# Final residual and layer-norm stage: work moved between the Pool and Vector engines, shorter normalisation arithmetic, Vector loop over the last column units rescheduled

A Trainium2 kernel in raw Bass, reviewed for correctness before it was run.

## The reference

~~~python
import numpy as np
import jax
import jax.numpy as jnp
def _softmax(x, axis=-1):
    return jax.nn.softmax(x, axis=axis)
def _gelu(x):
    return jax.nn.gelu(x, approximate=True)
def _silu(x):
    return jax.nn.silu(x)
def _sigmoid(x):
    return jax.nn.sigmoid(x)
def _layernorm(x, axis=-1, eps=1e-05):
    m = jnp.mean(x, axis=axis, keepdims=True)
    v = jnp.var(x, axis=axis, keepdims=True)
    return (x - m) / jnp.sqrt(v + eps)
def _scatter_add(tgt, idx, src, axis=0):
    return tgt.at[idx].add(src)
def _segment_sum(src, seg, n):
    return jax.ops.segment_sum(src, seg, n)
kernel_name = 'mk_adj_resnorm_d1_adj_r2_2c1de7'
def setup_inputs(seed: int=0):
    np.random.seed(seed)
    _w = jnp.asarray
    def _rec_inputs():
        import jax
        import jax.numpy as jnp
        _gk = jax.random.key(seed)
        x = -0.000929 + 1 * jax.random.normal(jax.random.fold_in(_gk, 1), (8192, 128), jnp.float32)
        _a = jax.random.bernoulli(jax.random.fold_in(_gk, 2), 0.000244141, (8192, 8192))
        _a = jnp.logical_or(_a, jnp.eye(8192, dtype=bool))
        _af = _a.astype(jnp.float32)
        _af = _af * jax.random.uniform(jax.random.fold_in(_gk, 3), (8192, 8192), jnp.float32, 0.05, 1)
        adj = _af
        return (x, adj)
    x, adj = _rec_inputs()
    def _L0_gnn_setup():
        import jax, jax.numpy as jnp
        import numpy as np
        N = 4096
        F_IN = 128
        F_OUT = 128
        key = jax.random.key(seed)
        k1, k2, k3, k4 = jax.random.split(key, 4)
        x = jax.random.normal(k1, (N, F_IN), dtype=jnp.float32)
        adjacency = jax.random.uniform(k2, (N, N), dtype=jnp.float32)
        W = jax.random.normal(k3, (F_OUT, F_IN), dtype=jnp.float32) * (1.0 / np.sqrt(F_IN))
        b = jax.random.normal(k4, (F_OUT,), dtype=jnp.float32) * 0.01
        return {'x': x, 'adjacency': adjacency, 'W': W, 'b': b}
    _L0_gnn_all = _L0_gnn_setup()
    _L0_gnn_in = {k: v for k, v in _L0_gnn_all.items() if k in ('W', 'b')}
    del _L0_gnn_all
    return {'x': x, 'adj': adj, 'L0_gnn_W': _L0_gnn_in['W'], 'L0_gnn_b': _L0_gnn_in['b']}
def reference(x, adj, L0_gnn_W, L0_gnn_b):
    import jax
    import jax.numpy as jnp
    def _L0_gnn_ref(x, adjacency, W, b):
        import jax, jax.numpy as jnp
        import numpy as np
        N = 4096
        F_IN = 128
        F_OUT = 128
        a_hat = adjacency + jnp.eye(adjacency.shape[0], dtype=adjacency.dtype)
        dinv = jnp.sum(a_hat, axis=1) ** (-0.5)
        a_norm = dinv[:, None] * a_hat * dinv[None, :]
        support = x @ W.T + b
        return a_norm @ support
    x = _layernorm(x + _L0_gnn_ref(x, adj, L0_gnn_W, L0_gnn_b), axis=-1)
    return x
_drawn_inputs = setup_inputs
def setup_inputs(seed=0):
    import zlib
    import numpy as np
    out = dict(_drawn_inputs(seed))
    spreads = {}
    factors = {'L0_gnn_b': 6.437}
    for name, (base, spread) in spreads.items():
        noise = np.random.default_rng([zlib.crc32(name.encode()), seed]).standard_normal(out[name].shape)
        drawn = base * np.exp(spread * noise) if base else spread * noise
        out[name] = jnp.asarray(drawn.astype(out[name].dtype))
    for name, factor in factors.items():
        out[name] = (out[name] * factor).astype(out[name].dtype)
    return out
~~~

## The kernel before

This version passed the check below.

~~~python
from contextlib import ExitStack
import concourse.bass as bass
from concourse import mybir
F32 = mybir.dt.float32
F32R = mybir.dt.float32r
BF16 = mybir.dt.bfloat16
ALU = mybir.AluOpType
ACT = mybir.ActivationFunctionType
AX_X = mybir.AxisListType.X
P = 128
T = 4
CH = T * P
U = 4
RING = U
RRING = 4
KEEP = 1
FIN = 4
V_LD = 2
V_R = 1
AHEAD = 2
R_FIRST = 2
EPS = 1e-5
def runs(first, end):
    trips = max(end - first, 0) // U
    looped = trips if trips > 1 else 0
    return ([(first, looped)] if looped else []) + [(k, 0) for k in range(first + looped * U, end)]
def each(eng, spans, body):
    for base, trips in spans:
        if trips:
            with eng.Fori(0, trips) as q:
                for i in range(base, base + U):
                    body(i, q)
        else:
            body(base, 0)
def resnorm_gnn(nc, x, adj, W, b, out):
    N, F = x.shape
    G = N // CH
    assert F == P and tuple(adj.shape) == (N, N) and N % CH == 0 and G > 2 * U
    LAST = G - 1
    def unit_row(g):
        return g * g
    def unit_d(g):
        return g * g + g
    def unit_c(g):
        return g * g + g + 1
    def l_before(g):
        return g * (g - 1) // 2
    def summed_before(g):
        return g * (g + 1) // 2
    def r_ringed(g):
        return max(G - 1 - g - KEEP, 0)
    def r_kept(g):
        return min(G - 1 - g, KEEP)
    def r_ringed_before(g):
        return sum(r_ringed(h) for h in range(g))
    def r_shared_before(g):
        return sum(r_ringed(h) + r_kept(h) for h in range(1, g))
    def c_kept(g):
        return min(g, KEEP)
    def ring_row(g):
        return g * g - sum(c_kept(h) for h in range(g))
    def ring_c(g):
        return ring_row(g) + g + 1
    def ring_unit(r):
        g = max(h for h in range(G) if ring_row(h) <= r)
        k = r - ring_row(g)
        return g, k, unit_row(g) + k + (c_kept(g) if k > g else 0)
    def c_row(g, i, q):
        return g - 1 - i if i < c_kept(g) and isinstance(q, int) else q * U + (i - KEEP)
    x_g = x.rearrange("(g t p) f -> g p t f", p=P, t=T)
    out_g = out.rearrange("(g t p) f -> g p t f", p=P, t=T)
    def group(ap, g):
        return ap[g] if isinstance(g, int) else ap[bass.ds(g, 1)].rearrange("a p t f -> (a p) t f")
    def chunk(g, c):
        return adj[bass.ds(g * CH, CH), bass.ds(c * CH, CH)].rearrange("(t p) c -> p t c", p=P)
    with ExitStack() as ctx:
        def sb(name, shape, dtype=F32):
            return ctx.enter_context(nc.sbuf_tensor(name, shape, dtype))
        def sem(name):
            return ctx.enter_context(nc.semaphore(name))
        def bank(name, n):
            return ctx.enter_context(nc.psum_tensor(name, [P, n, CH], F32))
        ring = sb("ring", [P, RING, T, CH])
        r_ring = sb("r_ring", [P, RRING, T, CH])
        support = sb("support", [P, G, T, F])
        y_acc = sb("y_acc", [P, LAST, CH])
        a_hi = sb("a_hi", [P, T, CH], F32R)
        a_lo = sb("a_lo", [P, T, CH], F32R)
        l_hi = sb("l_hi", [P, 2, T, F], F32R)
        l_lo = sb("l_lo", [P, 2, T, F], F32R)
        d_hi = sb("d_hi", [P, T, F], F32R)
        d_lo = sb("d_lo", [P, T, F], F32R)
        unused_r = sb("unused_r", [P, T - V_R, CH], BF16)
        unused_ld = sb("unused_ld", [P, T - V_LD, CH], BF16)
        part = sb("part", [P, 2, T, G])
        row_sum = sb("row_sum", [P, 2, T])
        deg = sb("deg", [P, G, T])
        dinv = sb("dinv", [P, G, T])
        neg_half = sb("neg_half", [P, T])
        ident = sb("ident", [P, P])
        w_rows = sb("w_rows", [P, F])
        w_t = sb("w_t", [P, F])
        bias = sb("bias", [P, F])
        x_rows = sb("x_rows", [P, FIN, T, F])
        flip = sb("flip", [P, 2, CH])
        kept = [sb(f"kept{d}", [P, d + 1, T, CH]) for d in range(1, KEEP + 1)]
        z = sb("z", [P, 2, T, F])
        stats = sb("stats", [P, 2, T, 6])
        halves = sb("halves", [P, FIN, 3, T])
        diff_sq = sb("diff_sq", [P, T])
        diff_var = sb("diff_var", [P, T])
        half_var = sb("half_var", [P, T])
        var_eps = sb("var_eps", [P, T])
        neg_mean = sb("neg_mean", [P, T])
        rstd = sb("rstd", [P, FIN, T])
        shift = sb("shift", [P, FIN, T])
        ps_t = bank("ps_t", T)
        ps_row = bank("ps_row", 1)
        ps_col = bank("ps_col", 2)
        ps_fin = bank("ps_fin", 1)
        const_in = sem("const_in")
        x_in = [sem(f"x_in{k}") for k in range(FIN)]
        ring_in = [sem(f"ring_in{k}") for k in range(RING)]
        r_in = [sem(f"r_in{k}") for k in range(RRING)]
        kept_in = [[sem(f"kept{d}_in{k}") for k in range(d + 1)] for d in range(1, KEEP + 1)]
        stored = [sem(f"stored{k}") for k in range(FIN)]
        zeroed = sem("zeroed")
        const_set = sem("const_set")
        wt_done = sem("wt_done")
        wt_copied = sem("wt_copied")
        xt_done = sem("xt_done")
        xt_copied = sem("xt_copied")
        sup_done = sem("sup_done")
        sup_copied = sem("sup_copied")
        trans_done = sem("trans_done")
        hi_done = sem("hi_done")
        lo_done = sem("lo_done")
        mm_done = sem("mm_done")
        ld_sum_v = sem("ld_sum_v")
        ld_sum_a = sem("ld_sum_a")
        r0_sum = sem("r0_sum")
        r_sum_v = sem("r_sum_v")
        r_sum_a = sem("r_sum_a")
        row_summed = sem("row_summed")
        deg_ready = sem("deg_ready")
        dinv_ready = sem("dinv_ready")
        ds_ready = sem("ds_ready")
        d_hi_ready = sem("d_hi_ready")
        d_lo_ready = sem("d_lo_ready")
        l_hi_ready = sem("l_hi_ready")
        l_lo_ready = sem("l_lo_ready")
        row_saved = sem("row_saved")
        col_added = sem("col_added")
        y_turned = sem("y_turned")
        y_read = sem("y_read")
        pool_step = sem("pool_step")
        z_scaled = sem("z_scaled")
        z_ready = sem("z_ready")
        stats_step = sem("stats_step")
        stats_ready = sem("stats_ready")
        scale_ready = sem("scale_ready")
        normed = sem("normed")
        block = ctx.enter_context(nc.Block())
        def early(g):
            return g <= LAST and r_ringed(g) + r_kept(g) + AHEAD > g - 1
        def r_with_c(g):
            return min(g - 1, r_ringed(g) + r_kept(g)) if g > 1 else R_FIRST
        def r_after_l(g):
            return min(r_with_c(g) + g, r_ringed(g) + r_kept(g))
        def total_first(g):
            return not early(g) or r_with_c(g) + g - 1 >= r_ringed(g) + r_kept(g)
        def rest_of_r(eng, g, ringed, with_kept):
            first = r_after_l(g)
            peeled = min(max(first, RRING), max(r_ringed(g), first))
            each(eng, [(k, 0) for k in range(first, min(peeled, r_ringed(g)))] + runs(peeled, r_ringed(g)), ringed)
            for m in range(max(first, r_ringed(g)), r_ringed(g) + r_kept(g)):
                with_kept(m - r_ringed(g) + 1)
        def ld_with_c(g, k):
            return [n for n in range(AHEAD) if max(g - AHEAD + n, 0) == k]
        def fin_row(i, q):
            return LAST if (isinstance(q, int) and i == 0) else c_row(LAST, i - 1, q)
        def ring_at(s0, i):
            return (s0 + i) % RING
        def ring_landed(eng, s0, i, q):
            eng.wait_ge(ring_in[ring_at(s0, i)], (q + ((s0 + i) // RING + 1)) * 16)
        def r_landed(eng, n0, i, q):
            eng.wait_ge(r_in[(n0 + i) % RRING], (q * (U // RRING) + ((n0 + i) // RRING + 1)) * 16)
        def kept_at(g, d):
            n = g % (d + 1)
            return kept[d - 1][:, n], kept_in[d - 1][n], (g // (d + 1) + 1) * 16
        @block.sync
        def _(sp):
            def load_ring(g, c, r0, i, q):
                if r0 + i >= RING:
                    h, k, last = ring_unit(r0 + i - RING)
                    if k <= h:
                        sp.wait_ge(ld_sum_v, q * U + (summed_before(h) + k + 1))
                        sp.wait_ge(ld_sum_a, q * U + (summed_before(h) + k + 1))
                    elif not isinstance(q, int):
                        sp.wait_ge(ld_sum_v, summed_before(h + 1))
                    sp.wait_ge(trans_done, (q * U + (last + 1)) * T)
                slot = ring_at(r0, i)
                sp.dma_start(ring[:, slot], chunk(g, c)).then_inc(ring_in[slot], 16)
            def load_ld(g):
                return lambda i, q: load_ring(g, q * U + i, ring_row(g), i, q)
            def load_c(g):
                def body(i, q):
                    if i >= c_kept(g):
                        load_ring(c_row(g, i, q), g, ring_c(g) - c_kept(g), i, q)
                return body
            def load_r(g):
                def body(i, q):
                    n0 = r_ringed_before(g)
                    if n0 + i >= RRING:
                        n = n0 + i - RRING
                        h = max(h for h in range(G) if r_ringed(h) and r_ringed_before(h) <= n)
                        count = (r_shared_before(h) if h else 0) + n - r_ringed_before(h) + 1
                        if h == 0:
                            sp.wait_ge(r0_sum, q * U + count)
                        else:
                            sp.wait_ge(r_sum_v, q * U + count)
                            sp.wait_ge(r_sum_a, q * U + count)
                    slot = (n0 + i) % RRING
                    sp.dma_start(r_ring[:, slot], chunk(g, q * U + (i + g + 1 + KEEP))).then_inc(r_in[slot], 16)
                return body
            def load_kept(g, d):
                to, landed, _ = kept_at(g, d)
                if g >= d + 1:
                    sp.wait_ge(trans_done, (unit_c(g - 1) + d) * T)
                sp.dma_start(to, chunk(g, g + d)).then_inc(landed, 16)
            sp.dma_start(w_rows[:], W).then_inc(const_in, 16)
            sp.dma_start(bias[:], b.rearrange("(a f) -> a f", a=1).to_broadcast([P, F])).then_inc(const_in, 16)
            load_ld(0)(0, 0)
            each(sp, [(k, 0) for k in range(RRING)] + runs(RRING, r_ringed(0)), load_r(0))
            for d in range(1, KEEP + 1):
                load_kept(0, d)
            def load_r_or_kept(g, m):
                if m < r_ringed(g):
                    load_r(g)(m, 0)
                elif m < r_ringed(g) + r_kept(g):
                    load_kept(g, m - r_ringed(g) + 1)
            for m in range(R_FIRST):
                load_r(1)(m, 0)
            for g in range(G):
                if g > 0 and early(g):
                    for k in range(g):
                        if k + AHEAD <= g:
                            load_ld(g)(k + AHEAD, 0)
                        load_r_or_kept(g, r_with_c(g) + k)
                    rest_of_r(sp, g, load_r(g), lambda d: load_kept(g, d))
                elif g > 0:
                    each(sp, [(k, 0) for k in range(1, min(g, RING))] + runs(RING, g), load_ld(g))
                    load_ld(g)(g, 0)
                if early(g + 1):
                    for k in range(g):
                        load_c(g)(k, 0)
                        if k < r_with_c(g + 1):
                            load_r_or_kept(g + 1, k)
                    for k in range(AHEAD):
                        load_ld(g + 1)(k, 0)
                elif g < LAST:
                    both = r_ringed(g + 1)
                    peeled = min(both, KEEP + RING)
                    each(sp, [(k, 0) for k in range(peeled)] + runs(peeled, both),
                         lambda i, q: (load_c(g)(i, q), load_r(g + 1)(i, q)))
                    hidden = g - AHEAD - KEEP
                    peeled = max(both, min(hidden, KEEP + RING))
                    each(sp, [(k, 0) for k in range(both, peeled)] + runs(peeled, hidden), load_c(g))
                    for d in range(1, r_kept(g + 1) + 1):
                        load_kept(g + 1, d)
                    for k in range(hidden, g):
                        load_c(g)(k, 0)
                    load_ld(g + 1)(0, 0)
                else:
                    each(sp, [(k, 0) for k in range(KEEP + RING)] + runs(KEEP + RING, g), load_c(g))
        @block.gpsimd
        def _(pool):
            nc.gpsimd.memset(ident[:], 0.0).then_inc(zeroed, 1)
            nc.gpsimd.memset(neg_half[:], -0.5).then_inc(const_set, 1)
            pool.wait_ge(zeroed, 1)
            nc.gpsimd.affine_select(out=ident[:], in_=ident[:], compare_op=ALU.not_equal, fill=1.0, base=0,
                                    pattern=[[-1, P]], channel_multiplier=1).then_inc(const_set, 1)
            pool.wait_ge(const_set, 2)
            for g in range(G):
                def stage_lo(i, q):
                    slot = (l_before(g) + i) % 2
                    pool.wait_ge(l_hi_ready, q * U + (l_before(g) + i + 1))
                    nc.gpsimd.tensor_tensor(l_lo[:, slot],
                                            support[:, bass.ds(q * U + i, 1)].rearrange("p a t f -> p (a t) f"),
                                            l_hi[:, slot].bitcast(F32), ALU.subtract).then_inc(l_lo_ready, 1)
                each(pool, runs(0, g), stage_lo)
                pool.wait_ge(deg_ready, g + 1)
                nc.gpsimd.tensor_tensor(dinv[:, g], deg[:, g], neg_half[:], ALU.pow).then_inc(dinv_ready, 1)
                pool.wait_ge(dinv_ready, g + 1)
                if g == 0:
                    pool.wait_ge(sup_copied, G)
                nc.gpsimd.tensor_tensor(support[:, g], support[:, g],
                                        dinv[:, g].unsqueeze(2).to_broadcast([P, T, F]), ALU.mult)\
                  .then_inc(ds_ready, 1)
            def add_x(e):
                slot = e % FIN
                pool.wait_ge(y_read, e + 1)
                nc.gpsimd.tensor_tensor(z[:, e % 2], z[:, e % 2],
                                        dinv[:, fin_row(e, 0)].unsqueeze(2).to_broadcast([P, T, F]),
                                        ALU.mult).then_inc(z_scaled, 1)
                pool.wait_ge(z_scaled, e + 1)
                pool.wait_ge(x_in[slot], ((G + e) // FIN + 1) * 16)
                nc.gpsimd.tensor_tensor(x_rows[:, slot], z[:, e % 2], x_rows[:, slot], ALU.add).then_inc(z_ready, 1)
            def scale(e):
                slot = e % FIN
                pool.wait_ge(stats_ready, e + 1)
                if e >= FIN:
                    pool.wait_ge(normed, e - FIN + 1)
                if e >= 1:
                    pool.wait_ge(scale_ready, e)
                nc.gpsimd.tensor_scalar(neg_mean[:], halves[:, slot, 0], -0.5, None, ALU.mult).then_inc(pool_step, 1)
                nc.gpsimd.tensor_scalar(half_var[:], halves[:, slot, 2], 1.0 / F, EPS, ALU.mult, ALU.add)\
                  .then_inc(pool_step, 1)
                nc.gpsimd.tensor_tensor(diff_sq[:], halves[:, slot, 1], halves[:, slot, 1], ALU.mult)\
                  .then_inc(pool_step, 1)
                pool.wait_ge(pool_step, 6 * e + 3)
                nc.gpsimd.tensor_scalar(diff_var[:], diff_sq[:], 0.25, None, ALU.mult).then_inc(pool_step, 1)
                pool.wait_ge(pool_step, 6 * e + 4)
                nc.gpsimd.tensor_tensor(var_eps[:], diff_var[:], half_var[:], ALU.add).then_inc(pool_step, 1)
                pool.wait_ge(pool_step, 6 * e + 5)
                nc.gpsimd.tensor_tensor(rstd[:, slot], var_eps[:], neg_half[:], ALU.pow).then_inc(pool_step, 1)
                pool.wait_ge(pool_step, 6 * e + 6)
                nc.gpsimd.tensor_tensor(shift[:, slot], neg_mean[:], rstd[:, slot], ALU.mult).then_inc(scale_ready, 1)
            for e in range(G):
                add_x(e)
                if e >= 1:
                    scale(e - 1)
            scale(G - 1)
        @block.scalar
        def _(act):
            def load_x(k, slot):
                act.dma_start(x_rows[:, slot], group(x_g, k)).then_inc(x_in[slot], 16)
            for k in range(FIN):
                load_x(k, k)
            act.wait_ge(wt_done, 1)
            nc.scalar.copy(w_t[:], ps_fin[:, 0, 0:F]).then_inc(wt_copied, 1)
            def copy_x(i, q, more):
                act.wait_ge(xt_done, q * U + i + 1)
                if i >= 2:
                    act.wait_ge(sup_done, q * U + (i - 1))
                nc.scalar.copy(flip[:, i % 2], ps_t[:, i % 2]).then_inc(xt_copied, 1)
                if more:
                    load_x(q * U + (i + FIN), i % FIN)
            def part_at(g, c, t):
                return part[:, g % 2, t, bass.ds(c, 1)]
            def sum_share(chunk_in, g, c, first, unused, summed, before, landed):
                def step(t):
                    if t == first:
                        if not isinstance(before, int) or before > 0:
                            act.wait_ge(summed, before)
                        landed()
                    done = nc.scalar.activation(unused[:, t - first], chunk_in[:, t], ACT.Copy,
                                                accum_out=part_at(g, c, t))
                    if t == T - 1:
                        done.then_inc(summed, 1)
                return [lambda t=t: step(t) for t in range(first, T)]
            def sum_ld(g, i, q):
                return sum_share(ring[:, ring_at(ring_row(g), i)], g, q * U + i, V_LD, unused_ld, ld_sum_a,
                                 q * U + (summed_before(g) + i), lambda: ring_landed(act, ring_row(g), i, q))
            def sum_r(g, i, q):
                n0 = r_ringed_before(g)
                return sum_share(r_ring[:, (n0 + i) % RRING], g, q * U + (i + g + 1 + KEEP), V_R, unused_r, r_sum_a,
                                 q * U + (r_shared_before(g) + i), lambda: r_landed(act, n0, i, q))
            def sum_kept(g, d):
                at, landed, value = kept_at(g, d)
                return sum_share(at, g, g + d, V_R, unused_r, r_sum_a, r_shared_before(g) + r_ringed(g) + d - 1,
                                 lambda: act.wait_ge(landed, value))
            each(act, [(0, 0), (1, 0)], lambda i, q: copy_x(i, q, True))
            for step in sum_ld(0, 0, 0):
                step()
            each(act, runs(2, G - FIN), lambda i, q: copy_x(i, q, True))
            for k in range(G - FIN, G):
                copy_x(k, 0, False)
            def stage_hi(g, i, q):
                if i + l_before(g) >= 2:
                    last = (unit_row(g) + i - 1) if i >= 2 else unit_d(g - 1)
                    act.wait_ge(mm_done, (q * U + last) * T)
                if i == 0:
                    act.wait_ge(ds_ready, g)
                nc.scalar.copy(l_hi[:, (l_before(g) + i) % 2],
                               support[:, bass.ds(q * U + i, 1)].rearrange("p a t f -> p (a t) f"))\
                  .then_inc(l_hi_ready, 1)
            def evac(s0, i, q, j):
                act.wait_ge(trans_done, (q * U + (s0 + i)) * T + (j + 1))
                if s0 + i >= 1:
                    act.wait_ge(mm_done, (q * U + (s0 + i - 1)) * T + (j + 1))
                nc.scalar.copy(a_hi[:, j], ps_t[:, j]).then_inc(hi_done, 1)
            def unit(s0, i, q, more=True, steps=()):
                steps = list(steps)
                for n, j in enumerate((2, 3, 0, 1)):
                    if n < 2 or more:
                        evac(s0, i + n // 2, q, j)
                    if n < len(steps) and steps[n]:
                        steps[n]()
                for step in steps[T:]:
                    step()
            def unit_l(g):
                def body(i, q):
                    unit(unit_row(g), i, q, True, [lambda: stage_hi(g, i + 1, q), *sum_ld(g, i + AHEAD, q)])
                return body
            def split_ds(g):
                act.wait_ge(ds_ready, g + 1)
                if g > 0:
                    act.wait_ge(mm_done, unit_row(g) * T)
                nc.scalar.copy(d_hi[:], support[:, g]).then_inc(d_hi_ready, 1)
            def sum_r_or_kept(g, m):
                if m < r_ringed(g):
                    return sum_r(g, m, 0)
                return sum_kept(g, m - r_ringed(g) + 1) if m < r_ringed(g) + r_kept(g) else []
            def run(steps):
                for step in steps:
                    step()
            evac(0, 0, 0, 0)
            evac(0, 0, 0, 1)
            for m in range(R_FIRST):
                run(sum_r(1, m, 0))
            for g in range(G):
                if g > 0 and early(g):
                    for k in range(g):
                        steps = [lambda: stage_hi(g, k + 1, 0)] if k + 1 < g else []
                        if k + AHEAD <= g:
                            steps += sum_ld(g, k + AHEAD, 0)
                        steps += sum_r_or_kept(g, r_with_c(g) + k)
                        if k == g - 1 and total_first(g):
                            steps = [None, None, lambda: split_ds(g)]
                        unit(unit_row(g), k, 0, True, steps)
                    rest_of_r(act, g, lambda i, q: run(sum_r(g, i, q)), lambda d: run(sum_kept(g, d)))
                elif g > 0:
                    each(act, runs(0, g - 1), unit_l(g))
                    unit(unit_row(g), g - 1, 0, True, [None, None, lambda: split_ds(g)])
                if not total_first(g):
                    split_ds(g)
                unit(unit_d(g), 0, 0)
                act.wait_ge(mm_done, (unit_d(g) + 1) * T)
                nc.scalar.copy(y_acc[:, g] if g < LAST else flip[:, 0], ps_row[:, 0]).then_inc(row_saved, 1)
                if g < LAST:
                    stage_hi(g + 1, 0, 0)
                if early(g + 1):
                    for k in range(g):
                        steps = sum_r_or_kept(g + 1, k) if k < r_with_c(g + 1) else []
                        for n in ld_with_c(g, k):
                            steps += sum_ld(g + 1, n, 0)
                        unit(unit_c(g), k, 0, True, steps)
                    if g == 0:
                        run(sum_ld(1, 0, 0) + sum_ld(1, 1, 0))
                elif g < LAST:
                    both = r_ringed(g + 1)
                    each(act, [(k, 0) for k in range(min(both, KEEP))] + runs(KEEP, both),
                         lambda i, q: unit(unit_c(g), i, q, True, sum_r(g + 1, i, q)))
                    hidden = g - AHEAD - KEEP
                    each(act, [(k, 0) for k in range(both, min(hidden, KEEP))] + runs(max(both, KEEP), hidden),
                         lambda i, q: unit(unit_c(g), i, q))
                    for n in range(KEEP):
                        steps = sum_kept(g + 1, n + 1) if n < r_kept(g + 1) else []
                        unit(unit_c(g), hidden + n, 0, True, steps)
                    for n in range(AHEAD):
                        unit(unit_c(g), hidden + KEEP + n, 0, True, sum_ld(g + 1, n, 0))
            def load_res(i, q):
                slot = i % FIN
                act.dma_start(x_rows[:, slot], group(x_g, fin_row(i, q))).then_inc(x_in[slot], 16)
            def norm(i, q, more):
                slot = i % FIN
                act.wait_ge(scale_ready, q * U + i + 1)
                for t in range(T):
                    done = nc.scalar.activation(x_rows[:, slot, t], x_rows[:, slot, t], ACT.Identity,
                                                bias=shift[:, slot, t:t + 1], scale=rstd[:, slot, t:t + 1])
                done.then_inc(normed, 1)
                if more:
                    act.wait_ge(stored[(i - 1) % FIN], (q + (i - 1) // FIN + 1) * 16)
                    load_res(i + FIN - 1, q)
                act.wait_ge(normed, q * U + i + 1)
                act.dma_start(group(out_g, fin_row(i, q)), x_rows[:, slot]).then_inc(stored[slot], 16)
            for e in range(FIN):
                load_res(e, 0)
            s0 = unit_c(LAST)
            LAG = 3
            peeled = LAG + 1 + KEEP
            for k in range(peeled):
                unit(s0, k, 0)
                if k >= LAG:
                    norm(k - LAG, 0, k > LAG)
            each(act, runs(peeled, LAST - 1),
                 lambda i, q: (unit(s0, i, q), norm(i - LAG, q, True)))
            unit(s0, LAST - 1, 0, False)
            for e in range(LAST - 1 - LAG, G):
                norm(e, 0, e + FIN - 1 < G)
            for k in range(FIN):
                act.wait_ge(stored[k], G // FIN * 16)
        @block.vector
        def _(dve):
            def sum_ld(g, i, q):
                ring_landed(dve, ring_row(g), i, q)
                nc.vector.tensor_reduce(part[:, g % 2, 0:V_LD, bass.ds(q * U + i, 1)].rearrange("p t a -> p (t a)"),
                                        ring[:, ring_at(ring_row(g), i), 0:V_LD], AX_X, ALU.add).then_inc(ld_sum_v, 1)
            def sum_r(g):
                def body(i, q):
                    n0 = r_ringed_before(g)
                    r_landed(dve, n0, i, q)
                    share = V_R if g else T
                    nc.vector.tensor_reduce(
                        part[:, g % 2, 0:share, bass.ds(q * U + (i + g + 1 + KEEP), 1)].rearrange("p t a -> p (t a)"),
                        r_ring[:, (n0 + i) % RRING, 0:share], AX_X, ALU.add).then_inc(r_sum_v if g else r0_sum, 1)
                return body
            def sum_kept(g, d):
                at, landed, value = kept_at(g, d)
                dve.wait_ge(landed, value)
                share = V_R if g else T
                nc.vector.tensor_reduce(part[:, g % 2, 0:share, g + d], at[:, 0:share], AX_X, ALU.add)\
                  .then_inc(r_sum_v if g else r0_sum, 1)
            def lo(s0, i, q, j):
                dve.wait_ge(hi_done, (q * U + (s0 + i)) * T + (j + 1))
                nc.vector.tensor_tensor(a_lo[:, j], ps_t[:, j], a_hi[:, j].bitcast(F32), ALU.subtract)\
                  .then_inc(lo_done, 1)
            def unit(s0, i, q, more=True, after_2=None, after_0=None):
                lo(s0, i, q, 2)
                if after_2:
                    after_2()
                lo(s0, i, q, 3)
                if more:
                    lo(s0, i + 1, q, 0)
                    if after_0:
                        after_0()
                    lo(s0, i + 1, q, 1)
            def unit_l(g):
                def body(i, q):
                    unit(unit_row(g), i, q, True, lambda: sum_ld(g, i + AHEAD, q))
                return body
            def total(g):
                dve.wait_ge(ld_sum_v, summed_before(g + 1))
                dve.wait_ge(ld_sum_a, summed_before(g + 1))
                if g == 0:
                    dve.wait_ge(r0_sum, r_ringed(0) + r_kept(0))
                else:
                    dve.wait_ge(r_sum_v, r_shared_before(g + 1))
                    dve.wait_ge(r_sum_a, r_shared_before(g + 1))
                nc.vector.tensor_reduce(row_sum[:, g % 2], part[:, g % 2], AX_X, ALU.add).then_inc(row_summed, 1)
                dve.wait_ge(row_summed, g + 1)
                nc.vector.tensor_scalar(deg[:, g], row_sum[:, g % 2], 1.0, None, ALU.add).then_inc(deg_ready, 1)
            def split_ds(g):
                dve.wait_ge(d_hi_ready, g + 1)
                nc.vector.tensor_tensor(d_lo[:], support[:, g], d_hi[:].bitcast(F32), ALU.subtract)\
                  .then_inc(d_lo_ready, 1)
            def add_c(g):
                def body(i, q):
                    n = l_before(g) + i
                    dve.wait_ge(mm_done, (q * U + (unit_c(g) + i + 1)) * T)
                    rows = y_acc[:, bass.ds(c_row(g, i, q), 1)].rearrange("p a c -> p (a c)")
                    to = rows if g < LAST else flip[:, (i + 1) % 2]
                    nc.vector.tensor_tensor(to, rows, ps_col[:, n % 2], ALU.add).then_inc(col_added, 1)
                return body
            def add_bias(i, q):
                dve.wait_ge(sup_done, q * U + i + 1)
                nc.vector.tensor_tensor(support[:, bass.ds(q * U + i, 1)].rearrange("p a t f -> p (a t) f"),
                                        ps_t[:, 2 + i % 2].rearrange("p (t f) -> p t f", f=F),
                                        bias[:].unsqueeze(1).to_broadcast([P, T, F]), ALU.add)\
                  .then_inc(sup_copied, 1)
            def sum_r_or_kept(g, m):
                if m < r_ringed(g):
                    sum_r(g)(m, 0)
                elif m < r_ringed(g) + r_kept(g):
                    sum_kept(g, m - r_ringed(g) + 1)
            sum_ld(0, 0, 0)
            dve.wait_ge(const_in, 32)
            each(dve, runs(0, r_ringed(0)), lambda i, q: (sum_r(0)(i, q), add_bias(i, q)))
            for k in range(r_ringed(0), G):
                add_bias(k, 0)
            for d in range(1, KEEP + 1):
                sum_kept(0, d)
            lo(0, 0, 0, 0)
            lo(0, 0, 0, 1)
            for g in range(G):
                if g > 0 and early(g):
                    for k in range(g):
                        def sums():
                            if k + AHEAD <= g:
                                sum_ld(g, k + AHEAD, 0)
                            sum_r_or_kept(g, r_with_c(g) + k)
                        if k == g - 1 and total_first(g):
                            total(g)
                            unit(unit_row(g), k, 0, True, None, lambda: split_ds(g))
                        else:
                            unit(unit_row(g), k, 0, True, sums)
                    rest_of_r(dve, g, sum_r(g), lambda d: sum_kept(g, d))
                elif g > 0:
                    each(dve, runs(0, g - 1), unit_l(g))
                    total(g)
                    unit(unit_row(g), g - 1, 0, True, None, lambda: split_ds(g))
                if not total_first(g):
                    total(g)
                    if g == 0:
                        for m in range(R_FIRST):
                            sum_r(1)(m, 0)
                    split_ds(g)
                unit(unit_d(g), 0, 0)
                if g > 0:
                    dve.wait_ge(row_saved, g)
                    dve.wait_ge(col_added, l_before(g))
                if early(g + 1):
                    for k in range(g):
                        def sums():
                            if k < r_with_c(g + 1):
                                sum_r_or_kept(g + 1, k)
                            for n in ld_with_c(g, k):
                                sum_ld(g + 1, n, 0)
                        unit(unit_c(g), k, 0, True, sums)
                        add_c(g)(k, 0)
                    if g == 0:
                        for n in range(AHEAD):
                            sum_ld(1, n, 0)
                elif g < LAST:
                    both = r_ringed(g + 1)
                    each(dve, [(k, 0) for k in range(min(both, KEEP))] + runs(KEEP, both),
                         lambda i, q: (unit(unit_c(g), i, q, True, lambda: sum_r(g + 1)(i, q)), add_c(g)(i, q)))
                    hidden = g - AHEAD - KEEP
                    each(dve, [(k, 0) for k in range(both, min(hidden, KEEP))] + runs(max(both, KEEP), hidden),
                         lambda i, q: (unit(unit_c(g), i, q), add_c(g)(i, q)))
                    for n in range(KEEP):
                        unit(unit_c(g), hidden + n, 0, True,
                             (lambda: sum_kept(g + 1, n + 1)) if n < r_kept(g + 1) else None)
                        add_c(g)(hidden + n, 0)
                    for n in range(AHEAD):
                        unit(unit_c(g), hidden + KEEP + n, 0, True, lambda: sum_ld(g + 1, n, 0))
                        add_c(g)(hidden + KEEP + n, 0)
            def read_y(i, q):
                e = q * U + i
                if i >= 2:
                    dve.wait_ge(z_ready, e - 1)
                dve.wait_ge(y_turned, e + 1)
                ds = support[:, bass.ds(fin_row(i, q), 1)].rearrange("p a t f -> p (a t) f")
                turned = ps_fin[:, 0].rearrange("p (t f) -> p t f", f=F)
                nc.vector.tensor_tensor(z[:, i % 2], turned, ds, ALU.add).then_inc(y_read, 1)
            def halve(i, q):
                slot = i % FIN
                e = q * U + i
                dve.wait_ge(z_ready, e + 1)
                for t in range(T):
                    done = nc.vector.bn_stats(stats[:, i % 2, t], x_rows[:, slot, t])
                done.then_inc(stats_step, 1)
                dve.wait_ge(stats_step, e + 1)
                mean_e, mean_o = stats[:, i % 2, :, 1], stats[:, i % 2, :, 4]
                nc.vector.tensor_tensor(halves[:, slot, 0], mean_e, mean_o, ALU.add)
                nc.vector.tensor_tensor(halves[:, slot, 1], mean_e, mean_o, ALU.subtract)
                nc.vector.tensor_tensor(halves[:, slot, 2], stats[:, i % 2, :, 2], stats[:, i % 2, :, 5], ALU.add)\
                  .then_inc(stats_ready, 1)
            def last(i, q, more=True):
                if i >= 2:
                    dve.wait_ge(y_turned, q * U + i)
                unit(unit_c(LAST), i, q, more)
                add_c(LAST)(i, q)
                if i >= 1:
                    halve(i - 1, q)
                read_y(i, q)
            each(dve, [(k, 0) for k in range(KEEP + 1)] + runs(KEEP + 1, LAST - 1), last)
            last(LAST - 1, 0, False)
            halve(LAST - 1, 0)
            read_y(LAST, 0)
            halve(LAST, 0)
        @block.tensor
        def _(pe):
            pe.wait_ge(const_in, 32)
            pe.wait_ge(const_set, 2)
            nc.tensor.transpose(ps_fin[:, 0, 0:F], w_rows[:], ident[:]).then_inc(wt_done, 1)
            def turn_x(i, q):
                slot = i % 2
                pe.wait_ge(x_in[i % FIN], (q + (i // FIN + 1)) * 16)
                if i >= 2:
                    pe.wait_ge(xt_copied, q * U + (i - 1))
                for t in range(T):
                    done = nc.tensor.transpose(ps_t[:, slot, t * P:(t + 1) * P], x_rows[:, i % FIN, t], ident[:])
                done.then_inc(xt_done, 1)
            def mul_x(i, q):
                slot = i % 2
                pe.wait_ge(xt_copied, q * U + i + 1)
                if i >= 2:
                    pe.wait_ge(sup_copied, q * U + (i - 1))
                for t in range(T):
                    to = ps_t[:, 2 + slot, t * F:(t + 1) * F]
                    done = nc.tensor.matmul(to, flip[:, slot, t * P:(t + 1) * P], w_t[:], start=True, stop=True)
                done.then_inc(sup_done, 1)
            turn_x(0, 0)
            pe.wait_ge(wt_copied, 1)
            each(pe, [(0, 0)] + [(k, 0) for k in range(1, 3)] + runs(3, G - 1),
                 lambda i, q: (turn_x(i + 1, q), mul_x(i, q)))
            mul_x(G - 1, 0)
            pe.wait_ge(sup_copied, G)
            def from_ring(r0, i, q):
                return ring[:, ring_at(r0, i)], lambda: ring_landed(pe, r0, i, q)
            def c_source(g, i, q):
                if i < c_kept(g) and isinstance(q, int):
                    at, landed, value = kept_at(g - 1 - i, i + 1)
                    return at, lambda: pe.wait_ge(landed, value)
                return from_ring(ring_c(g) - c_kept(g), i, q)
            def turn(source, j):
                at, landed = source
                if j == 0:
                    landed()
                for t in range(T):
                    done = nc.tensor.transpose(ps_t[:, j, t * P:(t + 1) * P], at[:, t, j * P:(j + 1) * P], ident[:])
                done.then_inc(trans_done, 1)
            def mul(s0, i, q, j, w_hi, w_lo, to, start, stop):
                pe.wait_ge(lo_done, (q * U + (s0 + i)) * T + (j + 1))
                nc.tensor.matmul(to, w_hi[:, j], a_hi[:, j], start=start, stop=False)
                nc.tensor.matmul(to, w_hi[:, j], a_lo[:, j], start=False, stop=False)
                nc.tensor.matmul(to, w_lo[:, j], a_hi[:, j], start=False, stop=stop).then_inc(mm_done, 1)
            def unit(s0, i, q, source, following, ready, w_hi, w_lo, to, opens, closes):
                turn(source, 2)
                ready()
                mul(s0, i, q, 0, w_hi, w_lo, to, opens, False)
                turn(source, 3)
                mul(s0, i, q, 1, w_hi, w_lo, to, False, False)
                if following:
                    turn(following, 0)
                mul(s0, i, q, 2, w_hi, w_lo, to, False, False)
                if following:
                    turn(following, 1)
                mul(s0, i, q, 3, w_hi, w_lo, to, False, closes)
            def unit_of_l(g):
                def body(i, q):
                    n = l_before(g) + i
                    def ready():
                        pe.wait_ge(l_lo_ready, q * U + (n + 1))
                        if i == 0:
                            pe.wait_ge(row_saved, g)
                    unit(unit_row(g), i, q, from_ring(ring_row(g), i, q), from_ring(ring_row(g), i + 1, q), ready,
                         l_hi[:, n % 2], l_lo[:, n % 2], ps_row[:, 0], i == 0, False)
                return body
            def unit_of_c(g, more=True):
                def body(i, q):
                    n = l_before(g) + i
                    def ready():
                        if n >= 2:
                            pe.wait_ge(col_added, q * U + (n - 1))
                    unit(unit_c(g), i, q, c_source(g, i, q), c_source(g, i + 1, q) if more else None, ready,
                         d_hi, d_lo, ps_col[:, n % 2], True, True)
                return body
            turn(from_ring(0, 0, 0), 0)
            turn(from_ring(0, 0, 0), 1)
            for g in range(G):
                if g > 0:
                    each(pe, [(0, 0)] + runs(1, g), unit_of_l(g))
                unit(unit_d(g), 0, 0, from_ring(ring_row(g), g, 0), c_source(g, 0, 0),
                     lambda: pe.wait_ge(d_lo_ready, g + 1), d_hi, d_lo, ps_row[:, 0], g == 0, True)
                if g < LAST:
                    each(pe, [(k, 0) for k in range(c_kept(g))] + runs(KEEP, g), unit_of_c(g))
            def turn_back(i, q):
                e = q * U + i
                if i == 0:
                    pe.wait_ge(row_saved, G)
                else:
                    pe.wait_ge(col_added, e + l_before(LAST))
                    pe.wait_ge(y_read, e)
                for t in range(T):
                    done = nc.tensor.transpose(ps_fin[:, 0, t * P:(t + 1) * P],
                                               flip[:, i % 2, t * P:(t + 1) * P], ident[:])
                done.then_inc(y_turned, 1)
            each(pe, [(k, 0) for k in range(KEEP)] + runs(KEEP, LAST - 1), lambda i, q: (unit_of_c(LAST)(i, q), turn_back(i, q)))
            unit_of_c(LAST, False)(LAST - 1, 0)
            turn_back(LAST - 1, 0)
            turn_back(LAST, 0)
_INS = ['x', 'adj', 'L0_gnn_W', 'L0_gnn_b']
def kernel(**inputs):
    import numpy as _np
    import concourse.bacc as _bacc
    from concourse import mybir as _mybir
    from concourse.bass_utils import run_bass_kernel_spmd as _run
    nc = _bacc.Bacc("TRN2", target_bir_lowering=False, num_devices=1)
    arrays, args = {}, []
    for name in _INS:
        a = _np.ascontiguousarray(inputs[name])
        arrays[f"in_{name}_dram"] = a
        args.append(nc.dram_tensor(f"in_{name}_dram", a.shape, _mybir.dt.from_np(a.dtype), kind="ExternalInput").ap())
    x = arrays["in_x_dram"]
    args.append(nc.dram_tensor("out_0_dram", x.shape, _mybir.dt.from_np(x.dtype), kind="ExternalOutput").ap())
    resnorm_gnn(nc, *args)
    r = _run(nc, [arrays], core_ids=[0])
    return r.results[0]["out_0_dram"]
~~~

## The change

The change shortens the tail of the kernel. The Pool engine adds each group's own share, `support * dinv`, into the residual rows ahead of time. The Vector engine then finishes a group with one fused multiply-add per tile, straight from the transposed PSUM result into `x_rows`. The statistics are rescaled by 2 and 4 so that Pool needs fewer dependent steps. `halve` and `make_z` are placed inside the Vector engine's matrix units, and the last unit is folded into the common loop.

~~~diff
--- before.py
+++ after.py
@@ -103,16 +103,15 @@
         bias = sb("bias", [P, F])
         x_rows = sb("x_rows", [P, FIN, T, F])
         flip = sb("flip", [P, 2, CH])
         kept = [sb(f"kept{d}", [P, d + 1, T, CH]) for d in range(1, KEEP + 1)]
-        z = sb("z", [P, 2, T, F])
+        own_share = sb("own_share", [P, T, F])
         stats = sb("stats", [P, 2, T, 6])
         halves = sb("halves", [P, FIN, 3, T])
         diff_sq = sb("diff_sq", [P, T])
-        diff_var = sb("diff_var", [P, T])
-        half_var = sb("half_var", [P, T])
-        var_eps = sb("var_eps", [P, T])
-        neg_mean = sb("neg_mean", [P, T])
+        m2_part = sb("m2_part", [P, T])
+        var4 = sb("var4", [P, T])
+        half_rstd = sb("half_rstd", [P, T])
         rstd = sb("rstd", [P, FIN, T])
         shift = sb("shift", [P, FIN, T])
         ps_t = bank("ps_t", T)
         ps_row = bank("ps_row", 1)
@@ -151,11 +150,11 @@
         l_lo_ready = sem("l_lo_ready")
         row_saved = sem("row_saved")
         col_added = sem("col_added")
         y_turned = sem("y_turned")
-        y_read = sem("y_read")
         pool_step = sem("pool_step")
-        z_scaled = sem("z_scaled")
+        own_scaled = sem("own_scaled")
+        base_ready = sem("base_ready")
         z_ready = sem("z_ready")
         stats_step = sem("stats_step")
         stats_ready = sem("stats_ready")
         scale_ready = sem("scale_ready")
@@ -296,42 +295,46 @@
                     pool.wait_ge(sup_copied, G)
                 nc.gpsimd.tensor_tensor(support[:, g], support[:, g],
                                         dinv[:, g].unsqueeze(2).to_broadcast([P, T, F]), ALU.mult)\
                   .then_inc(ds_ready, 1)
-            def add_x(e):
+            def prepare(e):
                 slot = e % FIN
-                pool.wait_ge(y_read, e + 1)
-                nc.gpsimd.tensor_tensor(z[:, e % 2], z[:, e % 2],
-                                        dinv[:, fin_row(e, 0)].unsqueeze(2).to_broadcast([P, T, F]),
-                                        ALU.mult).then_inc(z_scaled, 1)
-                pool.wait_ge(z_scaled, e + 1)
+                rows = fin_row(e, 0)
+                if e >= 1:
+                    pool.wait_ge(base_ready, e)
+                nc.gpsimd.tensor_tensor(own_share[:], support[:, rows],
+                                        dinv[:, rows].unsqueeze(2).to_broadcast([P, T, F]),
+                                        ALU.mult).then_inc(own_scaled, 1)
+                pool.wait_ge(own_scaled, e + 1)
                 pool.wait_ge(x_in[slot], ((G + e) // FIN + 1) * 16)
-                nc.gpsimd.tensor_tensor(x_rows[:, slot], z[:, e % 2], x_rows[:, slot], ALU.add).then_inc(z_ready, 1)
+                nc.gpsimd.tensor_tensor(x_rows[:, slot], own_share[:], x_rows[:, slot], ALU.add)\
+                  .then_inc(base_ready, 1)
             def scale(e):
                 slot = e % FIN
                 pool.wait_ge(stats_ready, e + 1)
                 if e >= FIN:
                     pool.wait_ge(normed, e - FIN + 1)
                 if e >= 1:
-                    pool.wait_ge(scale_ready, e)
-                nc.gpsimd.tensor_scalar(neg_mean[:], halves[:, slot, 0], -0.5, None, ALU.mult).then_inc(pool_step, 1)
-                nc.gpsimd.tensor_scalar(half_var[:], halves[:, slot, 2], 1.0 / F, EPS, ALU.mult, ALU.add)\
+                    pool.wait_ge(scale_ready, 2 * e)
+                nc.gpsimd.tensor_scalar(m2_part[:], halves[:, slot, 2], 4.0 / F, 4.0 * EPS, ALU.mult, ALU.add)\
                   .then_inc(pool_step, 1)
                 nc.gpsimd.tensor_tensor(diff_sq[:], halves[:, slot, 1], halves[:, slot, 1], ALU.mult)\
                   .then_inc(pool_step, 1)
-                pool.wait_ge(pool_step, 6 * e + 3)
-                nc.gpsimd.tensor_scalar(diff_var[:], diff_sq[:], 0.25, None, ALU.mult).then_inc(pool_step, 1)
-                pool.wait_ge(pool_step, 6 * e + 4)
-                nc.gpsimd.tensor_tensor(var_eps[:], diff_var[:], half_var[:], ALU.add).then_inc(pool_step, 1)
-                pool.wait_ge(pool_step, 6 * e + 5)
-                nc.gpsimd.tensor_tensor(rstd[:, slot], var_eps[:], neg_half[:], ALU.pow).then_inc(pool_step, 1)
-                pool.wait_ge(pool_step, 6 * e + 6)
-                nc.gpsimd.tensor_tensor(shift[:, slot], neg_mean[:], rstd[:, slot], ALU.mult).then_inc(scale_ready, 1)
+                pool.wait_ge(pool_step, 4 * e + 2)
+                nc.gpsimd.tensor_tensor(var4[:], m2_part[:], diff_sq[:], ALU.add).then_inc(pool_step, 1)
+                pool.wait_ge(pool_step, 4 * e + 3)
+                nc.gpsimd.tensor_tensor(half_rstd[:], var4[:], neg_half[:], ALU.pow).then_inc(pool_step, 1)
+                pool.wait_ge(pool_step, 4 * e + 4)
+                nc.gpsimd.tensor_tensor(shift[:, slot], halves[:, slot, 0], half_rstd[:], ALU.mult)\
+                  .then_inc(scale_ready, 1)
+                nc.gpsimd.tensor_scalar(rstd[:, slot], half_rstd[:], 2.0, None, ALU.mult).then_inc(scale_ready, 1)
+            pool.wait_ge(ds_ready, G)
+            for e in range(FIN - 1):
+                prepare(e)
             for e in range(G):
-                add_x(e)
-                if e >= 1:
-                    scale(e - 1)
-            scale(G - 1)
+                scale(e)
+                if e + FIN - 1 < G:
+                    prepare(e + FIN - 1)
         @block.scalar
         def _(act):
             def load_x(k, slot):
                 act.dma_start(x_rows[:, slot], group(x_g, k)).then_inc(x_in[slot], 16)
@@ -464,9 +467,9 @@
                 slot = i % FIN
                 act.dma_start(x_rows[:, slot], group(x_g, fin_row(i, q))).then_inc(x_in[slot], 16)
             def norm(i, q, more):
                 slot = i % FIN
-                act.wait_ge(scale_ready, q * U + i + 1)
+                act.wait_ge(scale_ready, q * (2 * U) + 2 * i + 2)
                 for t in range(T):
                     done = nc.scalar.activation(x_rows[:, slot, t], x_rows[:, slot, t], ACT.Identity,
                                                 bias=shift[:, slot, t:t + 1], scale=rstd[:, slot, t:t + 1])
                 done.then_inc(normed, 1)
@@ -625,16 +628,17 @@
                         add_c(g)(hidden + n, 0)
                     for n in range(AHEAD):
                         unit(unit_c(g), hidden + KEEP + n, 0, True, lambda: sum_ld(g + 1, n, 0))
                         add_c(g)(hidden + KEEP + n, 0)
-            def read_y(i, q):
+            def make_z(i, q):
                 e = q * U + i
-                if i >= 2:
-                    dve.wait_ge(z_ready, e - 1)
+                dve.wait_ge(base_ready, e + 1)
                 dve.wait_ge(y_turned, e + 1)
-                ds = support[:, bass.ds(fin_row(i, q), 1)].rearrange("p a t f -> p (a t) f")
-                turned = ps_fin[:, 0].rearrange("p (t f) -> p t f", f=F)
-                nc.vector.tensor_tensor(z[:, i % 2], turned, ds, ALU.add).then_inc(y_read, 1)
+                for t in range(T):
+                    d = dinv[:, bass.ds(fin_row(i, q), 1), t]
+                    done = nc.vector.scalar_tensor_tensor(x_rows[:, i % FIN, t], ps_fin[:, 0, t * P:(t + 1) * P], d,
+                                                          x_rows[:, i % FIN, t], ALU.mult, ALU.add)
+                done.then_inc(z_ready, 1)
             def halve(i, q):
                 slot = i % FIN
                 e = q * U + i
                 dve.wait_ge(z_ready, e + 1)
@@ -642,24 +646,25 @@
                     done = nc.vector.bn_stats(stats[:, i % 2, t], x_rows[:, slot, t])
                 done.then_inc(stats_step, 1)
                 dve.wait_ge(stats_step, e + 1)
                 mean_e, mean_o = stats[:, i % 2, :, 1], stats[:, i % 2, :, 4]
-                nc.vector.tensor_tensor(halves[:, slot, 0], mean_e, mean_o, ALU.add)
+                nc.vector.scalar_tensor_tensor(halves[:, slot, 0], mean_e, -1.0, mean_o, ALU.mult, ALU.subtract)
                 nc.vector.tensor_tensor(halves[:, slot, 1], mean_e, mean_o, ALU.subtract)
                 nc.vector.tensor_tensor(halves[:, slot, 2], stats[:, i % 2, :, 2], stats[:, i % 2, :, 5], ALU.add)\
                   .then_inc(stats_ready, 1)
-            def last(i, q, more=True):
+            def last(i, q):
+                unit(unit_c(LAST), i, q, i < LAST - 1,
+                     (lambda: halve(i - 2, q)) if i >= 2 else None, (lambda: make_z(i - 1, q)) if i >= 1 else None)
+                if i == LAST - 1:
+                    make_z(i - 1, q)
                 if i >= 2:
                     dve.wait_ge(y_turned, q * U + i)
-                unit(unit_c(LAST), i, q, more)
                 add_c(LAST)(i, q)
-                if i >= 1:
-                    halve(i - 1, q)
-                read_y(i, q)
-            each(dve, [(k, 0) for k in range(KEEP + 1)] + runs(KEEP + 1, LAST - 1), last)
-            last(LAST - 1, 0, False)
+            each(dve, [(k, 0) for k in range(KEEP + 2)] + runs(KEEP + 2, LAST), last)
+            halve(LAST - 2, 0)
+            make_z(LAST - 1, 0)
             halve(LAST - 1, 0)
-            read_y(LAST, 0)
+            make_z(LAST, 0)
             halve(LAST, 0)
         @block.tensor
         def _(pe):
             pe.wait_ge(const_in, 32)
@@ -752,9 +757,9 @@
                 if i == 0:
                     pe.wait_ge(row_saved, G)
                 else:
                     pe.wait_ge(col_added, e + l_before(LAST))
-                    pe.wait_ge(y_read, e)
+                    pe.wait_ge(z_ready, e)
                 for t in range(T):
                     done = nc.tensor.transpose(ps_fin[:, 0, t * P:(t + 1) * P],
                                                flip[:, i % 2, t * P:(t + 1) * P], ident[:])
                 done.then_inc(y_turned, 1)
~~~

## The check

The check is the build for the chip, then a run in the instruction-level simulator with its race detector on. The run must end, and the outputs must be finite and agree with the reference within bounds. The ways it can end:

A. it passes
B. a data race: two accesses to the same memory (SBUF, PSUM or DRAM) that nothing orders, a PSUM bank conflict among them
C. a semaphore race: a wait that different increments can meet, or an increment or clear that is not ordered with a wait and can change what the wait sees
D. deadlock or hang: instructions wait on each other for ever, whether the build finds the cycle, the simulator stops, or the run times out
E. NaN or inf turns up in an output or on the way
F. wrong values: finite, but they differ from the reference by more than the check allows
G. a read of memory that was never written or still holds another tile's data, or an access out of bounds
H. the build refuses the kernel: no space, an operand or instruction that the hardware rules do not allow, or a check of the builder such as low-precision accumulation
I. the chip stops the program with an error

## The review, before the run

Sizes: G = 16, LAST = 15, U = FIN = 4, KEEP = 1, T = 4. The last row's column units are 241 to 255, since `unit_c(15)` = 225 + 15 + 1 = 241 and there are 15 of them.

**Vector loop over the last units (least trusted).** The old code ran `runs(KEEP + 1, LAST - 1)` and then the explicit call `last(LAST - 1, 0, False)`. The new code runs `[(k, 0) for k in range(KEEP + 2)] + runs(KEEP + 2, LAST)`.
- `runs(3, 15)` gives trips = 12 // 4 = 3 and returns `[(3, 3)]`, with nothing left to peel.
- `each` then emits one hardware loop whose body has Python `i` = 3, 4, 5, 6 and a register `q` = 0..2. Unit 14 is therefore `i` = 6 with `q` = 2.
- `last` decides the end by Python `i` alone: `i < LAST - 1` is 6 < 14, which is true, and `if i == LAST - 1` is false. Every looped trip is built with `more` true.

On the final trip `unit` therefore calls `lo(s0, i + 1, q, 0)`. That waits for `hi_done` ≥ (2·4 + 241 + 7)·4 + 1 = 1025.

ACT ends with `unit(s0, LAST - 1, 0, False)`, which skips the evacuations of a following unit. PE likewise ends with `unit_of_c(LAST, False)`. Total `hi_done` is 256·4 = 1024, so the wait cannot be met.

With the Vector engine stopped there, the others stop too:
- `make_z(13)` and `add_c(14)` never run.
- PE's `turn_back(14)` waits for `col_added` and `z_ready`.
- Pool's `scale(13)` waits for `stats_ready` 14.
- ACT's `norm(13)` waits for `scale_ready`.

No other path raises `hi_done`.

**Earlier trips.** `make_z(i-1)` waits for `turn_back(i-1)`, which PE issues before unit i. `turn_back(i-1)` needs `make_z(i-2)` and `add_c(i-2)`, both in earlier trips. `halve(i-2)` precedes `make_z(i-1)`. No cycle before the last trip.

**`x_rows`.** The load is covered by `x_in` (80 for the first residual use of each slot). Pool's add signals `base_ready`, `make_z` signals `z_ready`, and `halve`, `scale` and `norm` follow. The slot is reloaded only after `stored`. Safe.

**`own_share`.** It is rewritten only after `base_ready` ≥ e, and read after `own_scaled`. `support` and `dinv` are covered by `pool.wait_ge(ds_ready, G)`. Safe.

**`ps_fin`.** PE overwrites it after `z_ready` ≥ e, and the Vector engine reads it after `y_turned` ≥ e + 1. It has its own bank. Safe.

**`flip`.** `add_c(1)` overwrites `flip[:, 0]`, and `make_z(0)` in the same trip has already waited for `y_turned` ≥ 1. Later trips wait for `y_turned` ≥ i. Safe.

**`halves` and `stats`.** `prepare(e+4)` comes after `scale(e+1)`, which waits for `scale(e)` to finish, so `halves` is free. `stats` is reused two groups later, after `z_ready` from a `make_z` issued behind the old reads. Safe.

**Pool counts.** `pool_step` rises four times per group, matching waits 4e+2, 4e+3 and 4e+4. `scale_ready` rises twice, matching `2 * e` on Pool and `q * (2 * U) + 2 * i + 2` on ACT. Safe.

**Numerics.** `halves[0]` = −2·mean and `var4` = 4(var + eps), so `half_rstd` = rstd/2. Then `shift` = −mean·rstd and `rstd` is doubled back. Correct.

**Operands.** `make_z` has one PSUM tensor input, within the limit the Trainium skill's "PSUM — Partial Sum Buffer" page states for the Vector engine. The per-partition scalar `dinv[:, bass.ds(fin_row(i, q), 1), t]` has a register-held offset, a new use here. A refusal by the builder is a small possibility.

Chances: A 4%, B 3%, C 2%, D 82%, E 1%, F 2%, G 1%, H 4%, I 1%.

Forecast: D

## The result

The version deadlocked.

~~~text
DeadlockException: Deadlock detected!
simulate(): machine quiescent with 18 timeline(s) still parked — deadlock:
  core 0 I-11485: parked on SemWait { wait: SyncWait { sync_type: semaphore, id: 128, ant_name: Some("hi_done"), wait_mode: sem_ge_reg, wait_value: None, wait_reg: Some("DVE_tmp_11482") }, receive_overhead_ns: 7 }
  core 0 I-11487: parked on DeviceAcquire { device: Engine { engine: DVE, component: WAIT_STAGE }, role: OTHER, parts: DeviceParts { mask: 65535, mode: 0 } }
  core 0 I-18746: parked on DeviceAcquire { device: Engine { engine: PE, component: WAIT_STAGE }, role: OTHER, parts: DeviceParts { mask: 65535, mode: 0 } }
  core 0 I-18746: parked on SemWait { wait: SyncWait { sync_type: semaphore, id: 150, ant_name: Some("z_ready"), wait_mode: sem_ge_imm, wait_value: Some(14), wait_reg: None }, receive_overhead_ns: 29 }
  core 0 I-18747: parked on DeviceAcquire { device: Engine { engine: PE, component: WAIT_STAGE }, role: OTHER, parts: DeviceParts { mask: 65535, mode: 0 } }
  core 0 I-18748: parked on DeviceAcquire { device: Engine { engine: PE, component: WAIT_STAGE }, role: OTHER, parts: DeviceParts { mask: 65535, mode: 0 } }
  core 0 I-18749: parked on DeviceAcquire { device: Engine { engine: PE, component: WAIT_STAGE }, role: OTHER, parts: DeviceParts { mask: 65535, mode: 0 } }
  core 0 I-18751: parked on DeviceAcquire { device: Engine { engine: PE, component: WAIT_STAGE }, role: OTHER, parts: DeviceParts { mask: 65535, mode: 0 } }
  core 0 I-18768: parked on SemWait { wait: SyncWait { sync_type: semaphore, id: 97, ant_name: Some("barrier_Pool_Activation_PE_DVE_SP_release"), wait_mode: sem_ge_imm, wait_value: Some(1), wait_reg: None }, receive_overhead_ns: 0 }
  core 0 I-2316: parked on SemWait { wait: SyncWait { sync_type: semaphore, id: 152, ant_name: Some("stats_ready"), wait_mode: sem_ge_imm, wait_value: Some(14), wait_reg: None }, receive_overhead_ns: 8 }
  core 0 I-7797: parked on SemWait { wait: SyncWait { sync_type: semaphore, id: 153, ant_name: Some("scale_ready"), wait_mode: sem_ge_imm, wait_value: Some(28), wait_reg: None }, receive_overhead_ns: 8 }
  core 0 I-7798: parked on DeviceAcquire { device: Engine { engine: Activation, component: WAIT_STAGE }, role: OTHER, parts: DeviceParts { mask: 65535, mode: 0 } }
  core 0 I-7799: parked on DeviceAcquire { device: Engine { engine: Activation, component: WAIT_STAGE }, role: OTHER, parts: DeviceParts { mask: 65535, mode: 0 } }
  core 0 I-7800: parked on DeviceAcquire { device: Engine { engine: Activation, component: WAIT_STAGE }, role: OTHER, parts: DeviceParts { mask: 65535, mode: 0 } }
[cut]
~~~

## The repair

A later version passed the same check. Against the failing version:

~~~diff
--- before.py
+++ after.py
@@ -659,7 +659,7 @@
                 if i >= 2:
                     dve.wait_ge(y_turned, q * U + i)
                 add_c(LAST)(i, q)
-            each(dve, [(k, 0) for k in range(KEEP + 2)] + runs(KEEP + 2, LAST), last)
+            each(dve, [(k, 0) for k in range(KEEP + 2)] + runs(KEEP + 2, LAST - 1) + [(LAST - 1, 0)], last)
             halve(LAST - 2, 0)
             make_z(LAST - 1, 0)
             halve(LAST - 1, 0)
~~~

## Why

The fault is the new final loop on the Vector engine, taken with the test inside `last`:

- `each(dve, [(k, 0) for k in range(KEEP + 2)] + runs(KEEP + 2, LAST), last)`
- `unit(unit_c(LAST), i, q, i < LAST - 1,` and `if i == LAST - 1:`

With G = 16, LAST is 15, and `runs(3, 15)` gives 12 // 4 = 3 trips. It returns `[(3, 3)]` and peels nothing. `each` emits one hardware loop whose body is written for Python `i` = 3 to 6, with `q` a register running 0 to 2. Unit 14 is therefore `i` = 6, `q` = 2.

The test `i < LAST - 1` is evaluated once, when the body is built, as 6 < 14. The body for unit 14 thus has `more` true, and the `i == LAST - 1` branch is never emitted in the loop.

In that last trip the Vector engine does `lo` for parts 2 and 3 of unit 14, with `halve(12)` between them. It then reaches `lo(s0, i + 1, q, 0)`, which waits for `hi_done` ≥ (8 + 241 + 7)·4 + 1 = 1025. ACT raises `hi_done` 256·4 = 1024 times. Its closing call, `unit(s0, LAST - 1, 0, False)`, skips the evacuations of a unit that does not exist.

ACT's last `evac` comes before its `norm` calls for groups 11 to 15 in code order. ACT is parked at `scale_ready` 28, which is `norm(13)` (2·13 + 2). All its increments therefore lie behind it. The DVE wait on `hi_done` is unsatisfiable on its own; the other waits follow from it:

- PE: `make_z(13)` comes after the blocked `lo`, so `z_ready` stays at 13. `turn_back(14)` waits for 14, as printed.
- Pool: `halve(13)` is after the loop, so `stats_ready` stays at 13. `scale(13)` waits for 14.
- ACT: Pool has finished `scale(0)` to `scale(12)`, so `scale_ready` is 26 against 28.

The printed `hi_done` wait uses a register and shows no value, which fits a wait inside the loop. The 1025 comes from the code.

The repair changes one line: `runs(KEEP + 2, LAST - 1) + [(LAST - 1, 0)]`. `runs(3, 14)` gives two looped trips and peels 11, 12 and 13. The appended item calls `last(14, 0)`, so `i < LAST - 1` is false, no following `lo` is emitted, and `make_z(13)` comes from the `i == LAST - 1` branch.

This cures the cause: the unmeetable wait no longer exists. The fused `make_z`, the rescaled statistics, the `scale_ready` counts and `own_share` are untouched, and they passed the same check in the later version.

The list of parked timelines is cut. What remains agrees with the counts above.

## On a chip

It would hang on a chip too: the Vector engine would wait for a 1025th increment that no instruction issues, and the run would end in a timeout. This rests on the code, and on the Trainium skill's page "Debugging Trainium Hangs", which lists unsatisfiable semaphore waits among the causes of kernel hangs; a chip run is not shown.

## The review in hindsight

The review was right. The step that decided it was to evaluate `runs(3, 15)` with real numbers, find that nothing is peeled, and see that unit 14 is built as `i` = 6 while "`last` decides the end by Python `i` alone". It then set the resulting wait of 1025 against ACT's total of 1024. The stalls it foresaw in Pool's `scale(13)` and ACT's `norm(13)` are in the message, with the values 14 and 28.

One detail is loose: "PE's `turn_back(14)` waits for `col_added` and `z_ready`" as a consequence of the stop. That call needs `col_added` ≥ 14 + 105 = 119. `add_c` for units 0 to 13 of the last row had already brought it to 119. Only `z_ready` was short, and that is the wait the tool printed.

The small chance given to a refusal of the register-held scalar offset `dinv[:, bass.ds(fin_row(i, q), 1), t]` did not come true: the program reached the simulator, and the later version passed with that line unchanged.

## What to carry to other kernels

When a hardware loop body is written from Python with an index split into a build-time part and a register part, any first-or-last test on the Python part alone is decided at build time and gives the same answer on every trip. When a peeled final iteration is folded into such a loop, compute what the span helper returns for the real sizes and check that the special iteration is still peeled. Then compare the largest wait value of the last trip with the total number of increments its producer issues.
